# Self-attention tail: last probability pair transposed on TensorE, with position-bias sums and weight splits rescheduled

A Trainium2 kernel in raw Bass, reviewed for correctness before it was run.

## The reference

~~~python
import numpy as np
import jax
import jax.numpy as jnp
def _softmax(x, axis=-1):
    return jax.nn.softmax(x, axis=axis)
def _gelu(x):
    return jax.nn.gelu(x, approximate=True)
def _silu(x):
    return jax.nn.silu(x)
def _sigmoid(x):
    return jax.nn.sigmoid(x)
def _layernorm(x, axis=-1, eps=1e-05):
    m = jnp.mean(x, axis=axis, keepdims=True)
    v = jnp.var(x, axis=axis, keepdims=True)
    return (x - m) / jnp.sqrt(v + eps)
def _scatter_add(tgt, idx, src, axis=0):
    return tgt.at[idx].add(src)
def _segment_sum(src, seg, n):
    return jax.ops.segment_sum(src, seg, n)
kernel_name = 'mk_perceiver_d1_seqx_r2_0d6eca'
def setup_inputs(seed: int=0):
    np.random.seed(seed)
    _w = jnp.asarray
    def _rec_inputs():
        import jax
        import jax.numpy as jnp
        _rk = jax.random.key(seed)
        x = 7.22e-05 + 1 * jax.random.normal(jax.random.fold_in(_rk, 1), (1, 256, 512), jnp.float32)
        _lenS = 256 - jax.random.randint(jax.random.fold_in(_rk, 7), (1,), 0, max(1, 256 // 4) + 1, jnp.int32)
        _lenS2 = 25088 - jax.random.randint(jax.random.fold_in(_rk, 8), (1,), 0, max(1, 25088 // 4) + 1, jnp.int32)
        _ctx_1024P = jax.random.normal(jax.random.fold_in(_rk, 11), (1, 16, 512), jnp.float32)
        _ctx_1024c = jax.random.dirichlet(jax.random.fold_in(_rk, 511), 0.3 * jnp.ones((16,), jnp.float32), (1, 25088))
        _ctx_1024t = jnp.einsum('bsk,bkd->bsd', _ctx_1024c, _ctx_1024P)
        _ctx_1024t = _ctx_1024t * jax.lax.rsqrt(jnp.mean(jnp.square(_ctx_1024t)) + 1e-12) * 0.953939
        ctx_1024 = 4.13588e-05 + 0.999923 * (_ctx_1024t + 0.3 * jax.random.normal(jax.random.fold_in(_rk, 611), (1, 25088, 512), jnp.float32))
        return (x, ctx_1024)
    x, ctx_1024 = _rec_inputs()
    def _L0_xattn_setup():
        import jax, jax.numpy as jnp
        import numpy as np
        H = 16
        DK = 64
        D_MODEL = 512
        key = jax.random.key(seed)
        ks = jax.random.split(key, 9)
        B, T, D = (4, 1024, D_MODEL)
        scale = 1.0 / np.sqrt(D)
        return {'Q': jax.random.normal(ks[0], (B, T, D), dtype=jnp.float32), 'K': jax.random.normal(ks[1], (B, T, D), dtype=jnp.float32), 'V': jax.random.normal(ks[2], (B, T, D), dtype=jnp.float32), 'Wq': jax.random.normal(ks[3], (D, D), dtype=jnp.float32) * scale, 'bq': jax.random.normal(ks[4], (D,), dtype=jnp.float32) * scale, 'Wk': jax.random.normal(ks[5], (D, D), dtype=jnp.float32) * scale, 'bk': jax.random.normal(ks[6], (D,), dtype=jnp.float32) * scale, 'Wv': jax.random.normal(ks[7], (D, D), dtype=jnp.float32) * scale, 'bv': jax.random.normal(ks[8], (D,), dtype=jnp.float32) * scale}
    _L0_xattn_all = _L0_xattn_setup()
    _L0_xattn_in = {k: v for k, v in _L0_xattn_all.items() if k in ('Wq', 'bq', 'Wk', 'bk', 'Wv', 'bv')}
    del _L0_xattn_all
    def _L0_attn_setup():
        import jax, jax.numpy as jnp
        import numpy as np
        B, L, D = (2, 1024, 512)
        H, K = (16, 16)
        HD = D // H
        def tisa_bias(offsets, amplitudes, sharpness, seq_len):
            rel = jnp.arange(-(seq_len - 1), seq_len, dtype=jnp.float32)
            diff = offsets[:, :, None] - rel[None, None, :]
            scores = jnp.sum(amplitudes[:, :, None] * jnp.exp(-jnp.abs(sharpness)[:, :, None] * diff * diff), axis=1)
            i = jnp.arange(seq_len)
            idx = i[:, None] - i[None, :] + (seq_len - 1)
            return scores[:, idx]
        key = jax.random.key(seed)
        k1, k2, k3, k4, k5 = jax.random.split(key, 5)
        x = jax.random.normal(k1, (B, L, D), dtype=jnp.float32)
        w_in = jax.random.normal(k2, (3 * D, D), dtype=jnp.float32) * 0.02
        kernel_offsets = jax.random.normal(k3, (H, K), dtype=jnp.float32) * 20.0
        kernel_amplitudes = 0.1 + 0.01 * jax.random.normal(k4, (H, K), dtype=jnp.float32)
        kernel_sharpness = 0.1 + 0.01 * jax.random.normal(k5, (H, K), dtype=jnp.float32)
        return {'x': x, 'w_in': w_in, 'kernel_offsets': kernel_offsets, 'kernel_amplitudes': kernel_amplitudes, 'kernel_sharpness': kernel_sharpness}
    _L0_attn_all = _L0_attn_setup()
    _L0_attn_in = {k: v for k, v in _L0_attn_all.items() if k in ('w_in', 'kernel_offsets', 'kernel_amplitudes', 'kernel_sharpness')}
    del _L0_attn_all
    def _L0_ffn_setup():
        import jax, jax.numpy as jnp
        import numpy as np
        E = 8
        TOP_K = 2
        DIM = 512
        HID = 1024
        key = jax.random.key(seed)
        k1, k2, k3, k4, k5 = jax.random.split(key, 5)
        s = 0.02
        x = jax.random.normal(k1, (2, 1024, DIM), dtype=jnp.float32)
        Wg = jax.random.normal(k2, (DIM, E), dtype=jnp.float32) * s
        W1 = jax.random.normal(k3, (E, DIM, HID), dtype=jnp.float32) * s
        W2 = jax.random.normal(k4, (E, DIM, HID), dtype=jnp.float32) * s
        W3 = jax.random.normal(k5, (E, HID, DIM), dtype=jnp.float32) * s
        return {'x': x, 'Wg': Wg, 'W1': W1, 'W2': W2, 'W3': W3}
    _L0_ffn_all = _L0_ffn_setup()
    _L0_ffn_in = {k: v for k, v in _L0_ffn_all.items() if k in ('Wg', 'W1', 'W2', 'W3')}
    del _L0_ffn_all
    return {'x': x, 'ctx_1024': ctx_1024, 'L0_xattn_Wq': _L0_xattn_in['Wq'], 'L0_xattn_bq': _L0_xattn_in['bq'], 'L0_xattn_Wk': _L0_xattn_in['Wk'], 'L0_xattn_bk': _L0_xattn_in['bk'], 'L0_xattn_Wv': _L0_xattn_in['Wv'], 'L0_xattn_bv': _L0_xattn_in['bv'], 'L0_attn_w_in': _L0_attn_in['w_in'], 'L0_attn_kernel_offsets': _L0_attn_in['kernel_offsets'], 'L0_attn_kernel_amplitudes': _L0_attn_in['kernel_amplitudes'], 'L0_attn_kernel_sharpness': _L0_attn_in['kernel_sharpness'], 'L0_ffn_Wg': _L0_ffn_in['Wg'], 'L0_ffn_W1': _L0_ffn_in['W1'], 'L0_ffn_W2': _L0_ffn_in['W2'], 'L0_ffn_W3': _L0_ffn_in['W3']}
def reference(x, ctx_1024, L0_xattn_Wq, L0_xattn_bq, L0_xattn_Wk, L0_xattn_bk, L0_xattn_Wv, L0_xattn_bv, L0_attn_w_in, L0_attn_kernel_offsets, L0_attn_kernel_amplitudes, L0_attn_kernel_sharpness, L0_ffn_Wg, L0_ffn_W1, L0_ffn_W2, L0_ffn_W3):
    import jax
    import jax.numpy as jnp
    def _L0_xattn_ref(Q, K, V, Wq, bq, Wk, bk, Wv, bv):
        import jax, jax.numpy as jnp
        import numpy as np
        H = 16
        DK = 64
        D_MODEL = 512
        B = Q.shape[0]
        def proj(x, W, b):
            y = jnp.einsum('btd,ed->bte', x, W) + b
            return y.reshape(B, -1, H, DK).transpose(0, 2, 1, 3)
        q = proj(Q, Wq, bq)
        k = proj(K, Wk, bk)
        v = proj(V, Wv, bv)
        scores = jnp.einsum('bhqd,bhkd->bhqk', q, k) / jnp.sqrt(jnp.float32(DK))
        attn = jax.nn.softmax(scores, axis=-1)
        out = jnp.einsum('bhqk,bhkd->bhqd', attn, v)
        return out.transpose(0, 2, 1, 3).reshape(B, -1, D_MODEL)
    def _L0_attn_ref(x, w_in, kernel_offsets, kernel_amplitudes, kernel_sharpness):
        import jax, jax.numpy as jnp
        import numpy as np
        B, L, D = (2, 1024, 512)
        H, K = (16, 16)
        HD = D // H
        def tisa_bias(offsets, amplitudes, sharpness, seq_len):
            rel = jnp.arange(-(seq_len - 1), seq_len, dtype=jnp.float32)
            diff = offsets[:, :, None] - rel[None, None, :]
            scores = jnp.sum(amplitudes[:, :, None] * jnp.exp(-jnp.abs(sharpness)[:, :, None] * diff * diff), axis=1)
            i = jnp.arange(seq_len)
            idx = i[:, None] - i[None, :] + (seq_len - 1)
            return scores[:, idx]
        b, l, d = x.shape
        proj = jnp.einsum('bld,ed->ble', x, w_in)
        k_, v_, q_ = (proj[..., :d], proj[..., d:2 * d], proj[..., 2 * d:])
        def heads(t):
            return t.reshape(b, l, H, HD).transpose(0, 2, 1, 3)
        q, k, v = (heads(q_), heads(k_), heads(v_))
        bias = tisa_bias(kernel_offsets, kernel_amplitudes, kernel_sharpness, l)
        scale = 1.0 / np.sqrt(HD).astype(np.float32)
        logits = jnp.einsum('bhld,bhmd->bhlm', q, k) * scale + bias[None]
        attn = jax.nn.softmax(logits, axis=-1)
        out = jnp.einsum('bhlm,bhmd->bhld', attn, v)
        return out.transpose(0, 2, 1, 3).reshape(b, l, d)
    def _L0_ffn_ref(x, Wg, W1, W2, W3):
        import jax, jax.numpy as jnp
        import numpy as np
        E = 8
        TOP_K = 2
        DIM = 512
        HID = 1024
        B, T, C = x.shape
        xf = x.reshape(-1, C)
        logits = xf @ Wg
        top_w, top_i = jax.lax.top_k(logits, TOP_K)
        top_w = jax.nn.softmax(top_w, axis=-1)
        one_hot = jax.nn.one_hot(top_i, E, dtype=xf.dtype)
        combine = jnp.einsum('nk,nke->ne', top_w, one_hot)
        h = jnp.einsum('nc,ech->enh', xf, W1)
        g = jnp.einsum('nc,ech->enh', xf, W2)
        y = jnp.einsum('enh,ehc->enc', jax.nn.silu(h) * g, W3)
        out = jnp.einsum('enc,ne->nc', y, combine)
        return out.reshape(B, T, C)
    x = x + _L0_xattn_ref(_layernorm(x, axis=-1), ctx_1024, ctx_1024, L0_xattn_Wq, L0_xattn_bq, L0_xattn_Wk, L0_xattn_bk, L0_xattn_Wv, L0_xattn_bv)
    x = x + _L0_attn_ref(_layernorm(x, axis=-1), L0_attn_w_in, L0_attn_kernel_offsets, L0_attn_kernel_amplitudes, L0_attn_kernel_sharpness)
    x = x + _L0_ffn_ref(_layernorm(x, axis=-1), L0_ffn_Wg, L0_ffn_W1, L0_ffn_W2, L0_ffn_W3)
    return x
_drawn_inputs = setup_inputs
def setup_inputs(seed=0):
    import zlib
    import numpy as np
    out = dict(_drawn_inputs(seed))
    spreads = {}
    factors = {'L0_xattn_bq': 6.398,
     'L0_xattn_bk': 64.0,
     'L0_attn_kernel_offsets': 63.53,
     'L0_attn_kernel_amplitudes': 64.0,
     'L0_attn_kernel_sharpness': 64.0}
    for name, (base, spread) in spreads.items():
        noise = np.random.default_rng([zlib.crc32(name.encode()), seed]).standard_normal(out[name].shape)
        drawn = base * np.exp(spread * noise) if base else spread * noise
        out[name] = jnp.asarray(drawn.astype(out[name].dtype))
    for name, factor in factors.items():
        out[name] = (out[name] * factor).astype(out[name].dtype)
    return out
~~~

## The kernel before

This version passed the check below.

Parts that the change does not touch are left out, as marked.

~~~python
import math
from contextlib import ExitStack
import concourse.bass as bass
from concourse import mybir
ALU = mybir.AluOpType
ACT = mybir.ActivationFunctionType
F16 = mybir.dt.float16
F32 = mybir.dt.float32
I32 = mybir.dt.int32
AX = mybir.AxisListType.X
P = 128
D = 512
DT = D // P
T = 256
S = 25088
CH = 512
NCH = S // CH
HC = CH // 2
NB = 8
DK = 64
W_SCALE = 16.0
Q_SCALE = 4.0
P_SCALE = 4096.0
Q, K, V = range(3)
P_SHIFT = math.log(P_SCALE)
A_SCALE = 16.0
LOGIT_SCALE = 1.0 / (W_SCALE * Q_SCALE * DK ** 0.5)
N_START = 1e30
NG = NB // 2
PV_LAG = 2
UNITS = 7
QUARTER = 256
EPS = 1e-5
H2 = 16
HD = D // H2
K2 = 16
E = 8
HID = 1024
PIECE = 256
NPC = HID // PIECE
NJ = E * NPC
FW_SCALE = 32.0
LAST = NCH - 1
HH_SCALE = 64.0
NR = E - 1
CAPS = [min(T, (2 * T // (j + 1) + 1) // 2 * 2) for j in range(NR)]
WT_SCALE = 2.0 ** 23
Y_SCALE = 16.0
SLOTS = 6
PARTS_AT = (1, 1, 2, 1, 2, 2, 3, 2, 2, 1, 2, 2, 2, 2, 2, 2, 2, 2, 2, 2, 2, 2, 2, 2, 2, 2, 2, 2, 2, 2, 2, 2, 3, 3, 3, 3, 3, 3, 3, 3, 2, 2, 2,
            0, 0, 0, 0, 0)
EARLY = 5
# ... lines 53 to 58 left out
ORDER = (None, 0, 6, 2, 5, 3, 4, 1)
# ... lines 60 to 82 left out
NSTEP = first_step(E)
SPARSE = [q for q in range(E) if not dense(q)]
RTILES = [(q, o, min(P, columns(q) - o)) for q in SPARSE for o in range(0, columns(q), P)]
SINGLES = [q for q in range(E) if columns(q) <= P]
XG = sum(columns(q) for q in SPARSE)
# ... lines 88 to 91 left out
def layer(nc, x, ctxt, wq, wk, wv, bv, cols, w_in_dram, wg, w1, w2, w3, out):
    with ExitStack() as ctx:
        def sb(name, shape, dt, stack=ctx):
            return stack.enter_context(nc.sbuf_tensor(name, shape, dt))
        def psum(name, banks):
            return ctx.enter_context(nc.psum_tensor(name, [P, banks, 512], F32))
        def sem(name):
            return ctx.enter_context(nc.semaphore(name))
        tisa_dram = nc.dram_tensor("tisa_scores", (H2, 2, T), F32, kind="Internal")
# ... lines 101 to 202 left out
        iota1 = sb("iota1", [P, T], F32)
        ident_s = sb("ident_s", [P, P], F16)
        all_s = sb("all_s", [P, P], F16)
        earlier_s = sb("earlier_s", [P, P], F16)
# ... lines 207 to 211 left out
        def y_out(q, i):
            b = y_banks(q)[i]
            return ps_o[:, b, :] if b < 2 else ps_proj[:, b, :]
        def lanes(t, n):
            q = pos_of(n)
            if paired(q):
                return t.rearrange("p (u c) -> p u c", u=2)[:, :, 0:columns(q)]
            return t[:, 0:columns(q)]
        ps_proj, ps_s, ps_o = psum("ps_proj", 4), psum("ps_s", 2), psum("ps_o", 2)
        turned_p = [sem(f"turned_p{g}") for g in range(NG)]
        wg_high, wg_low = sem("wg_high"), sem("wg_low")
# ... lines 223 to 229 left out
        w_in_high, w_in_low = [sem(f"w_in_high{i}") for i in range(3)], [sem(f"w_in_low{i}") for i in range(3)]
        turned2 = [sem(f"turned2{i}") for i in range(4)]
        piece_loaded, out_stored = [sem(f"piece_loaded{i}") for i in range(4)], sem("out_stored")
        pool_step, ident_ready, sel_ready = sem("pool_step"), sem("ident_ready"), sem("sel_ready")
# ... lines 234 to 240 left out
        q_done, q_ready, w_high, w_split = sem("q_done"), sem("q_ready"), sem("w_high"), sem("w_split")
        state_ready, bias_ready = sem("state_ready"), sem("bias_ready")
        ctx_high, ctx_low = sem("ctx_high"), sem("ctx_low")
        t_sum, t_high, s_sum = sem("t_sum"), sem("t_high"), [sem("s_sum0"), sem("s_sum1")]
        unit_done, seeded, m5_done, u4_done, c22_done = sem("unit_done"), sem("seeded"), sem("m5_done"), sem("u4_done"), sem("c22_done")
        block_high, block_low = sem("block_high"), sem("block_low")
        s_done, cmax_done, nmax_done, exp_done = sem("s_done"), sem("cmax_done"), sem("nmax_done"), sem("exp_done")
        p_high, p_low, pv_done = sem("p_high"), sem("p_low"), sem("pv_done")
        dmax_done, alpha_done, scaled, added = sem("dmax_done"), sem("alpha_done"), sem("scaled"), sem("added")
        l_step = sem("l_step")
        stream_ready = sem("stream_ready")
        kq_done, kq_high, kq_low = sem("kq_done"), sem("kq_high"), sem("kq_low")
        v2_done, v2_high, v2_low = sem("v2_done"), sem("v2_high"), sem("v2_low")
        s2_done, logit_done, max2_done, nmax2_done, exp2_done = (sem("s2_done"), sem("logit_done"), sem("max2_done"), sem("nmax2_done"),
                                                                 sem("exp2_done"))
        p2_high, p2_low, pv2_done, ones_ready = sem("p2_high"), sem("p2_low"), sem("pv2_done"), sem("ones_ready")
        gate_done, gate_diff, gate_exp, x_high, x_split = sem("gate_done"), sem("gate_diff"), sem("gate_exp"), sem("x_high"), sem("x_split")
        piece_high, piece_low, piece_low_p = sem("piece_high"), sem("piece_low"), sem("piece_low_p")
        scaled_p = sem("scaled_p")
        const_ready, chosen_ready, counted, which_ready = sem("const_ready"), sem("chosen_ready"), sem("counted"), sem("which_ready")
        xt_done, picked, weight_split = sem("xt_done"), sem("picked"), sem("weight_split")
        gathered, gat_high, gat_low = sem("gathered"), sem("gat_high"), sem("gat_low")
        y_high, scattered, stream_step = sem("y_high"), sem("scattered"), sem("stream_step")
        hg_done, silu_done, hh_done, hh_high, hh_low = sem("hg_done"), sem("silu_done"), sem("hh_done"), sem("hh_high"), sem("hh_low")
        y_done, first_half, combined = sem("y_done"), sem("first_half"), sem("combined")
        LOOP_END = NCH - 5
        CROSS_PV = NG * NCH
        def score_banks(c, g):
            if isinstance(c, int) and c == LAST and g == 3:
                return ps_proj[:, 0:2, :]
            return (ps_s[:, :, :], ps_o[:, :, :])[g % 2]
        def out_bank(c, half):
            return ps_o[:, 0, :] if isinstance(c, int) and c == LAST and half else ps_proj[:, 3, :]
        KQ_BANK = (ps_o[:, 0, :], ps_o[:, 1, :], ps_s[:, 0, :], ps_s[:, 1, :])
        PAIRS = H2 // 2
# ... lines 276 to 282 left out
        PLAIN = ((0, 3), (1, 2))
# ... lines 284 to 288 left out
        def half_bank(n):
            return ps_proj[:, n, :].rearrange("p (t k) -> p t k", t=2)
        block = ctx.enter_context(nc.Block())
        def cross_steps(eng, step):
# ... lines 293 to 313 left out
        def _(sp):
# ... lines 315 to 361 left out
            def load_piece(i, src=None):
                for n, w in enumerate((w1, w2, w3)):
                    a = w[i] if src is None else w[bass.ds(src, 1)].rearrange("a p c -> p (a c)")
                    sp.dma_start(wst[:, i, n, :], a).then_inc(piece_loaded[i], 16)
            load_piece(0)
            load_piece(1)
            sp.dma_start(wg_sb[:, :, :], wg).then_inc(wg_loaded, 16)
            def turn_p2(p):
                if p >= 4:
                    sp.wait_ge(pv2_done, 2 * (p - 3))
                elif p >= 2:
                    sp.wait_ge(v2_done, 2)
                for k, split in enumerate((p2_high, p2_low)):
                    sp.wait_ge(split, p + 1)
                    sp.dma_start_transpose(pt2_s[:, p % 4, k, :, :], p2_s[:, p % 2, k, :]).then_inc(turned2[p % 4], 16)
            for p in range(PAIRS):
                turn_p2(p)
            for i in range(2, 4):
                load_piece(i)
            sp.wait_ge(which_ready, 1)
            for q in range(1, E):
                expert = sp.value_load(whichi[0:1, ORDER[q]:ORDER[q] + 1], min_val=1, max_val=E - 1)
                for i in range(NPC):
                    old = NPC * (q - 1) + i
                    sp.wait_ge(piece_low, lows_through(old, 2, False))
                    if lows_through(old, 2, True):
                        sp.wait_ge(piece_low_p, lows_through(old, 2, True))
                    load_piece(i, expert * NPC + i)
            for r in range(2):
                sp.wait_ge(stream_step, 2 * sum(dense(q) for q in range(E)) + 1 + r)
                sp.dma_start(out.rearrange("a (t r) d -> t (a r) d", r=2)[:, r, :], stream[:, r, :]).then_inc(out_stored, 16)
            sp.wait_ge(out_stored, 32)
        @block.gpsimd
        def _(pool):
# ... lines 396 to 537 left out
            for e in range(E):
                pool.memset(expert_c[:, :, e:e + 1], float(e))
                ins = pool.memset(tie_c[:, e:e + 1], float(E - 1 - e) if e else -1e5)
            ins.then_inc(const_ready, 1)
            for p in range(PAIRS):
                half = slice(2 * (p % 2), 2 * (p % 2) + 2)
                pool.wait_ge(p2_high, p + 1)
                pool.tensor_tensor(out=p2_s[:, p % 2, 1, :], in0=prob2[:, half, :].rearrange("p h c -> p (h c)"),
                                   in1=p2_s[:, p % 2, 0, :], op=ALU.subtract).then_inc(p2_low, 1)
            def piece_lows_p(j, n):
                k = lows_through(j, n, True) - 1
# ... lines 549 to 562 left out
        def _(act):
            def root(i):
                act.wait_ge(var_ready, i + 1)
                act.activation(rstd[:, :], rstd[:, :], ACT.Sqrt).then_inc(root_done, 1)
            act.dma_start(cols_sb[:, :], cols).then_inc(small_loaded, 16)
            act.dma_start(bvb[:, :], bv.partition_broadcast(P)).then_inc(small_loaded, 16)
            def ctx_highs(k, odd, half):
                if half == 0:
                    act.wait_ge(ctx_loaded[odd], 8 * k + (16 - 8 * odd))
                    act.activation(ctx_s[odd][0][:, 0:2, :, :].rearrange("p b t k -> p (b t) k"), ctx_f[odd][:, :, 0:QUARTER],
                                   ACT.Copy).then_inc(ctx_high, 1)
                else:
                    act.activation(ctx_s[odd][0][:, 2, :, :], ctx_f[odd][:, 2:4, QUARTER:CH], ACT.Copy).then_inc(ctx_high, 1)
            def sum_highs(k, odd, half):
                act.wait_ge(t_sum, 4 * k - 1 + half)
                act.activation(ctx_s[odd][0][:, 3 + 2 * half:5 + 2 * half, :, :], t_f[:, 2 * half:2 * half + 2, :, :],
                               ACT.Copy).then_inc(t_high, 1)
            def weight_high(m, half):
                w, high = w_f[1 + m], (wk_s, wv_s)[m][0]
# ... lines 582 to 585 left out
                if half == 0:
                    act.activation(high[:, 0, :, :], w[:, 0:2, 0:QUARTER], ACT.Copy, scale=W_SCALE).then_inc(w_high, 1)
                    act.activation(a21_s(m, 0), w[:, 0:2, QUARTER:D], ACT.Copy, scale=W_SCALE).then_inc(w_high, 1)
                else:
                    for t in range(2):
# ... lines 591 to 623 left out
            def copy_m5(k, h):
                g = 2 * k + h
                act.wait_ge(unit_done, units_through(g) + 2)
                if not isinstance(k, int) or g >= 3:
                    act.wait_ge(c22_done, g - 2)
                act.activation(m5_f[:, :, :], half_bank(bank(h, 2)), ACT.Copy).then_inc(m5_done, 1)
            def block_highs(k, h, which, odd):
                role, i, j = which
# ... lines 632 to 662 left out
            def p_highs(c, g):
                act.wait_ge(exp_done, NG * c + g + 1)
                fc, fg = back(c, g, 2)
                if exists(fc, 0):
                    act.wait_ge(turned_p[fg], 32 * fc + 32)
                act.activation(p_s[:, g % 2, 0, :], prob[:, g % 2, :], ACT.Copy, scale=P_SCALE).then_inc(p_high, 1)
            def w_in_highs(i, half):
                rows = slice(2 * half, 2 * half + 2)
                if i == V:
                    act.wait_ge(w_in_loaded[V], 16)
                    act.activation(w_in_s[V][0][:, rows, :], w_in_f[V][:, rows, :], ACT.Copy, scale=FW_SCALE).then_inc(w_in_high[V], 1)
                else:
                    act.wait_ge(w_in_scaled[i], half + 1)
                    act.activation(w_in_s[i][0][:, rows, :], w_in_f[i][:, rows, :], ACT.Copy).then_inc(w_in_high[i], 1)
            def tisa_args():
                act.wait_ge(tisa_cols, 2)
# ... lines 679 to 749 left out
            for i in (Q, V):
                for half in range(2):
                    w_in_highs(i, half)
            root(1)
            def x_highs(i):
                for r in range(2):
                    act.wait_ge(ln_turned, 2 * i + r + 1)
                    act.activation(x_s[0][:, :, r * P:(r + 1) * P], ps_s[:, r, :].rearrange("p (t c) -> p t c", t=DT),
                                   ACT.Copy).then_inc(x_high, 1)
            def kq_highs(e):
                act.wait_ge(kq_done, e + 1)
                act.activation(kq_s[0][:, e, :, :].rearrange("p i c -> p (i c)"), KQ_BANK[e], ACT.Copy,
                               scale=A_SCALE / FW_SCALE).then_inc(kq_high, 1)
            def v2_highs(r):
                act.wait_ge(v2_done, r + 1)
                act.activation(v2_s[0][:, r * D:(r + 1) * D], ps_o[:, r, :], ACT.Copy, scale=A_SCALE / FW_SCALE).then_inc(v2_high, 1)
            def exps2(p):
                if p == 0:
# ... lines 768 to 772 left out
                if p >= 2:
                    act.wait_ge(p2_low, p - 1)
                act.wait_ge(nmax2_done, p + 1)
                for j in range(2):
# ... lines 777 to 781 left out
            def p2_highs(p):
                act.wait_ge(exp2_done, p + 1)
                if p >= 2:
                    act.wait_ge(turned2[(p - 2) % 4], 32 * ((p - 2) // 4) + 32)
                act.activation(p2_s[:, p % 2, 0, :], prob2[:, 2 * (p % 2):2 * (p % 2) + 2, :].rearrange("p h c -> p (h c)"),
                               ACT.Copy).then_inc(p2_high, 1)
            def piece_highs(j, n):
                if n == 0:
                    act.wait_ge(piece_loaded[j % 4], 48 * (j // 4) + 48)
                if j >= SLOTS:
                    if n < 2:
                        act.wait_ge(hg_done, last_of_piece(j - SLOTS) + 1)
                    else:
                        act.wait_ge(y_done, last_of_piece(j - SLOTS) + 1)
                act.activation(weights(0, j)[:, n, :], wst[:, j % 4, n, :], ACT.Copy, scale=FW_SCALE).then_inc(piece_high, 1)
            x_highs(1)
            kq_highs(0)
            kq_highs(1)
            for p in range(PAIRS):
                exps2(p)
                if p == 2:
                    v2_highs(1)
                p2_highs(p)
                if p == 1:
                    kq_highs(2)
                    v2_highs(0)
                if p == 2:
                    kq_highs(3)
            for n in range(3):
                piece_highs(0, n)
            act.wait_ge(wg_loaded, 16)
            act.activation(wg_s[0][:, :, :], wg_sb[:, :, :], ACT.Copy, scale=FW_SCALE).then_inc(wg_high, 1)
            for n in range(EARLY - 3):
                piece_highs(1, n)
            root(2)
            x_highs(2)
            act.wait_ge(gate_diff, 1)
            act.activation(gone[:, 5, :], gone[:, 4, :], ACT.Exp, scale=1.0 / FW_SCALE).then_inc(gate_exp, 1)
            def take_gathered(k):
                q, o, w = RTILES[k]
                at = gathered_at(q) + o
                act.wait_ge(gathered, k + 1)
                act.activation(xg_s[0][:, :, at:at + w], ps_proj[:, 2, :].rearrange("p (t c) -> p t c", t=DT)[:, :, 0:w], ACT.Copy)
                act.activation(place[:, k, :], ps_s[:, 0, 0:T], ACT.Copy).then_inc(gat_high, 1)
            def y_highs(q):
                act.wait_ge(y_done, first_step(q + 1))
                for i in range(row_tiles(q)):
                    k = tile_of(q, i)
                    if k >= 2:
                        act.wait_ge(scattered, k - 1)
                    act.activation(y_s[0][:, k % 2, :], y_out(q, i), ACT.Copy,
                                   scale=wslot[:, k:k + 1]).then_inc(y_high, 1)
            for n in range(NSTEP):
                act.wait_ge(hg_done, n + 1)
                if n >= 2:
                    act.wait_ge(hh_done, n - 1)
                act.activation(lanes(act_sb[:, n % 2, :], n), lanes(ps_proj[:, n % 2, 0:T], n), ACT.Silu,
                               scale=1.0 / FW_SCALE).then_inc(silu_done, 1)
                parts = parts_of(n)
                for j, p in parts[0:1]:
                    piece_highs(j, p)
                act.wait_ge(hh_done, n + 1)
                act.activation(lanes(hh_s[0][:, n % 4, :], n), lanes(hh[:, n % 2, :], n), ACT.Copy).then_inc(hh_high, 1)
                if 0 <= n - first_step(1) < len(RTILES):
                    take_gathered(n - first_step(1))
# ... lines 847 to 850 left out
                for j, p in parts[1:]:
                    piece_highs(j, p)
        @block.vector
        def _(dve):
# ... lines 855 to 933 left out
            def bias_row(r):
                dve.tensor_tensor(xb[:, r, :], stream[:, r, :], bvb[:, :], ALU.add)
            def tisa_scores():
                dve.wait_ge(tisa_summed, 1)
                dve.tensor_copy(reli[0:H2, :].bitcast(F32), ps_proj[0:H2, 2, :]).then_inc(tisa_out, 1)
            def split_q(half):
                dve.wait_ge(q_done, half + 1)
# ... lines 941 to 1049 left out
                    if strassen:
                        block_lows(c + 1, h, C12, 1 - odd)
                    if strassen:
                        block_lows(c + 1, h, C22, 1 - odd)
                    if isinstance(c, int) and (c, h) == (0, 0):
                        weight_sum_lows(1, (1,))
                    if isinstance(c, int) and c == LOOP_END:
                        if h == 0:
                            tisa_columns()
                        bias_row(h)
            def last_step():
                block_lows(LAST, 1, C21, LAST % 2)
                maxima(LAST, 0, LAST % 2)
                add_o(LAST - 1, 0)
                maxima(LAST, 1, LAST % 2)
                p_lows(LAST, 0)
                maxima(LAST, 2, LAST % 2)
                add_o(LAST - 1, 1)
                p_lows(LAST, 1)
                maxima(LAST, 3, LAST % 2)
                tisa_scores()
                last_base(0)
                p_lows(LAST, 2)
                p_lows(LAST, 3)
                last_o(0)
                last_base(1)
                link(last_o(1))
            for half in range(2):
                weight_low(0, half)
                first_low(half)
            dve.wait_ge(small_loaded, 32)
# ... lines 1081 to 1113 left out
            def logits(p):
# ... lines 1115 to 1120 left out
                for j in range(2):
                    h, slot = 2 * p + j, 2 * (p % 2) + j
                    bias = bass.AP(tisa, h * 3 * P + 2 * P - 1, [[H2 * 3 * P, P], [P, 2], [-1, 2 * P]])
                    ins = dve.scalar_tensor_tensor(out=logit[:, slot, :].rearrange("p (r k) -> p r k", r=2),
                                                   in0=ps_proj[:, slot, :].rearrange("p (r k) -> p r k", r=2),
                                                   scalar=float(HD) ** -0.5 / A_SCALE ** 2, in1=bias, op0=ALU.mult, op1=ALU.add)
                ins.then_inc(logit_done, 1)
                dve.wait_ge(logit_done, p + 1)
                dve.tensor_reduce(nmax2[:, 0, p % 2, :], logit[:, slots, :].rearrange("p h (r k) -> p (h r) k", r=2), AX, ALU.max,
                                  negate=True).then_inc(max2_done, 1)
            def attended(half):
                cols = slice(half * QUARTER, (half + 1) * QUARTER)
# ... lines 1133 to 1140 left out
                return stats(stream, half)
            def piece_lows(j, n):
                dve.wait_ge(piece_high, 3 * j + n + 1)
                dve.scalar_tensor_tensor(out=weights(1, j)[:, n, :], in0=wst[:, j % 4, n, :], scalar=FW_SCALE,
                                         in1=weights(0, j)[:, n, :], op0=ALU.mult, op1=ALU.subtract).then_inc(piece_low, 1)
            x_lows(1)
            w_in_lows(V, 0)
            w_in_lows(V, 1)
            kq_lows(0)
            for p in range(PAIRS):
                logits(p)
                if p == 0:
                    kq_lows(1)
                if p == 2:
                    kq_lows(2)
                    v2_lows(0)
                if p == 3:
                    v2_lows(1)
                    kq_lows(3)
            attended(0)
            for n in range(3):
                piece_lows(0, n)
            dve.wait_ge(wg_high, 1)
            dve.scalar_tensor_tensor(out=wg_s[1][:, :, :], in0=wg_sb[:, :, :], scalar=FW_SCALE, in1=wg_s[0][:, :, :],
                                     op0=ALU.mult, op1=ALU.subtract).then_inc(wg_low, 1)
            piece_lows(1, 0)
            link(attended(1))
            normalised(stream)
            x_lows(2)
            g0, rank, eq, first, rest, eq2, second = (gate[:, i, :, :] for i in range(7))
            m1, m2, c1, c2, diff, ex, den, wt1 = (gone[:, i, :] for i in range(8))
            def spread(v):
                return v.unsqueeze(2).to_broadcast([P, 2, E])
            def route():
                dve.wait_ge(gate_done, 1)
                link(dve.tensor_copy(g0, ps_s[:, 0, 0:2 * E].rearrange("p (r e) -> p r e", r=2)))
                link(dve.tensor_reduce(m1, g0, AX, ALU.max))
                link(dve.tensor_tensor(eq, g0, spread(m1), ALU.is_equal))
                link(dve.tensor_tensor(eq, eq, rank, ALU.mult))
                link(dve.tensor_reduce(c1, eq, AX, ALU.max))
                link(dve.tensor_tensor(first, eq, spread(c1), ALU.is_equal))
                link(dve.scalar_tensor_tensor(out=rest, in0=first, scalar=-1e30, in1=g0, op0=ALU.mult, op1=ALU.add))
                link(dve.tensor_reduce(m2, rest, AX, ALU.max))
                dve.tensor_tensor(diff, m2, m1, ALU.subtract).then_inc(gate_diff, 1)
                link(dve.tensor_tensor(eq2, rest, spread(m2), ALU.is_equal))
# ... lines 1186 to 1191 left out
            def experts_by_rank():
# ... lines 1193 to 1195 left out
                link(dve.tensor_tensor(total, cnt[:, 0, 0, :], cnt[:, 0, 1, :], ALU.add))
                dve.wait_ge(const_ready, 1)
                link(dve.scalar_tensor_tensor(out=key, in0=total, scalar=float(E), in1=tie_c[:, :], op0=ALU.mult, op1=ALU.add))
                link(dve.tensor_tensor(above[:, :, :], key.unsqueeze(1).to_broadcast([P, E, E]),
# ... lines 1200 to 1237 left out
            def take_gathered(k):
                q, o, w = RTILES[k]
                at = gathered_at(q) + o
                dve.wait_ge(gathered, k + 1)
                dve.tensor_copy(xg_s[1][:, :, at:at + w], ps_proj[:, 3, :].rearrange("p (t c) -> p t c", t=DT)[:, :, 0:w])
                dve.tensor_scalar(wslot[:, k:k + 1], ps_s[:, 1, 0:1], Y_SCALE / WT_SCALE, None, ALU.mult).then_inc(gat_low, 1)
            def take_y(q):
# ... lines 1245 to 1262 left out
                        k = tile_of(q, i)
                        dve.wait_ge(y_high, k + 1)
                        dve.scalar_tensor_tensor(out=y_s[1][:, k % 2, :], in0=bank, scalar=wslot[:, k:k + 1],
                                                 in1=y_s[0][:, k % 2, :], op0=ALU.mult, op1=ALU.subtract).then_inc(combined, 1)
            def take_scattered():
                dve.wait_ge(scattered, len(RTILES))
                for r in range(2):
                    dve.wait_ge(stream_step, taken[0] - 1)
                    taken[0] += 1
                    dve.scalar_tensor_tensor(out=stream[:, r, :], in0=ps_s[:, r, :], scalar=1.0 / Y_SCALE, in1=stream[:, r, :],
                                             op0=ALU.mult, op1=ALU.add).then_inc(stream_step, 1)
            taken = [0]
            for e in range(E):
                dve.memset(gate[:, 1, :, e:e + 1], float(E - e))
            route()
            for n in range(NSTEP + 2):
                if n < NSTEP:
                    dve.wait_ge(silu_done, n + 1)
                    if n >= 2:
                        dve.wait_ge(hh_low, n - 1)
                    dve.scalar_tensor_tensor(out=lanes(hh[:, n % 2, :], n), in0=lanes(ps_proj[:, n % 2, T:2 * T], n),
                                             scalar=HH_SCALE / FW_SCALE, in1=lanes(act_sb[:, n % 2, :], n), op0=ALU.mult,
                                             op1=ALU.mult).then_inc(hh_done, 1)
                    for j, p in parts_of(n)[0:1]:
                        piece_lows(j, p)
                    dve.wait_ge(hh_high, n + 1)
                    dve.tensor_tensor(lanes(hh_s[1][:, n % 4, :], n), lanes(hh[:, n % 2, :], n), lanes(hh_s[0][:, n % 4, :], n),
                                      ALU.subtract).then_inc(hh_low, 1)
                    if 0 <= n - first_step(1) < len(RTILES):
                        take_gathered(n - first_step(1))
                for q in ends_at(n - 2):
                    take_y(q)
                if n < NSTEP:
                    for j, p in parts_of(n)[1:]:
                        piece_lows(j, p)
                if n == 0:
                    experts_by_rank()
# ... lines 1300 to 1313 left out
        def _(pe):
            THREE = ((0, 0), (1, 0), (0, 1))
# ... lines 1316 to 1321 left out
            pe.wait_ge(ident_ready, 1)
            def tisa_scores():
                pe.wait_ge(sel_ready, 2)
                pe.wait_ge(tisa_exp, 2)
                for g in range(2):
                    ins = pe.matmul(ps_proj[0:H2, 2, :], tsel[:, g, :], tisa_e[:, g, :], start=(g == 0), stop=(g == 1))
                ins.then_inc(tisa_summed, 1)
            def project_q():
# ... lines 1330 to 1454 left out
                        vc, vg = back(c, 2 * h + half, PV_LAG)
                        if exists(vc, 0):
                            weigh(vc, vg, odd if 2 * h + half >= PV_LAG else 1 - odd)
                    units(M1)
                    if exists(c, 0):
                        scores(c, 2 * h, odd)
                        scores(c, 2 * h + 1, odd)
                    units(M5, M6, M2)
                    weighted(0)
                    weighted(1)
                    units(M7, M3, M4)
            def last_step():
                odd = LAST % 2
                scores(LAST, 0, odd)
                scores(LAST, 1, odd)
                weigh(LAST - 1, 2, 1 - odd)
                scores(LAST, 2, odd)
                weigh(LAST - 1, 3, 1 - odd)
                scores(LAST, 3, odd)
                tisa_scores()
                for g in range(NG):
                    weigh(LAST, g, odd)
            plain_k()
            plain_v(0)
            plain_v(1)
            turn(0)
            plain_v(2)
            project_q()
            plain_v(3)
            cross_steps(pe, lambda c, odd: None if not after(c, 0) or isinstance(c, int) and c > LAST
                        else last_step() if isinstance(c, int) and c == LAST else step(c, odd))
            def keep_busy(count):
                for _ in range(count):
                    pe.matmul(ps_proj[:, 0, :], w_in_s[K][0][:, 0, 0:P], w_in_s[K][0][:, 1, :], start=True, stop=True)
            pe.wait_ge(w_in_low[K], 2)
            keep_busy(8)
# ... lines 1491 to 1510 left out
                        ins = pe.matmul(ps_o[:, r, :], x_s[a][:, t, r * P:(r + 1) * P], w_in_s[V][b][:, t, :],
                                        start=(t == 0 and k == 0), stop=(t == DT - 1 and k == 2))
                ins.then_inc(v2_done, 1)
            def scores2(e):
                pe.wait_ge(kq_low, e + 1)
                if e:
                    pe.wait_ge(logit_done, 2 * e)
                for r in range(2):
                    for n, (a, b) in enumerate(THREE):
                        for j in range(4):
                            rows = slice(HD * j, HD * j + HD)
                            ins = pe.matmul(ps_proj[:, j, r * T:(r + 1) * T], kq_s[a][rows, e, 1, r * P:(r + 1) * P],
                                            kq_s[b][rows, e, 0, :], start=(n == 0), stop=(n == 2))
                ins.then_inc(s2_done, 1)
            def weigh2(p):
                pe.wait_ge(turned2[p % 4], 32 * (p // 4) + 32)
                if p == 0:
                    pe.wait_ge(v2_low, 2)
                    pe.wait_ge(ones_ready, 1)
                if p % 4 == 0:
                    pe.wait_ge(kq_low, 3 + p // 4)
                for j in range(2):
                    g = 2 * p + j
                    for r in range(2):
                        col = 8 * r + g % 8
                        for s in range(2):
                            for a in range(2):
                                pe.matmul(ps_o[:, g // 8, col:col + 1], pt2_s[:, p % 4, a, 4 * j + 2 * r + s, :], ones[:, :],
                                          start=(s == 0 and a == 0), stop=(s == 1 and a == 1))
                        for s in range(2):
                            for n, (a, b) in enumerate(THREE):
                                col = r * QUARTER + (g % 8) * HD
                                ins = pe.matmul(ps_s[:, g // 8, col:col + HD], pt2_s[:, p % 4, a, 4 * j + 2 * r + s, :],
                                                v2_s[b][:, s * D + g * HD:s * D + (g + 1) * HD],
                                                start=(s == 0 and n == 0), stop=(s == 1 and n == 2))
                    ins.then_inc(pv2_done, 1)
            project_kq(0)
            project_kq(1, (K,))
            scores2(0)
            project_kq(1, (Q,))
            project_kq(2)
            project_v2(0)
            scores2(1)
            project_v2(1)
            project_kq(3)
            weigh2(0)
            scores2(2)
            weigh2(1)
            weigh2(2)
            scores2(3)
            for p in range(3, PAIRS):
                weigh2(p)
            pe.wait_ge(logit_done, PAIRS)
            keep_busy(9)
            turn(2)
            keep_busy(6)
            pe.wait_ge(x_split, 4)
            def route():
                pe.wait_ge(wg_low, 1)
                for r in range(2):
                    for t in range(DT):
                        for k, (a, b) in enumerate(THREE):
                            ins = pe.matmul(ps_s[:, 0, r * E:(r + 1) * E], x_s[a][:, t, r * P:(r + 1) * P], wg_s[b][:, t, :],
                                            start=(t == 0 and k == 0), stop=(t == DT - 1 and k == 2))
                ins.then_inc(gate_done, 1)
            def count():
                pe.wait_ge(chosen_ready, 1)
                pe.wait_ge(const_ready, 1)
                for i, m in enumerate((all_s, earlier_s)):
                    ins = pe.matmul(ps_s[:, 0, 32 + 2 * E * i:32 + 2 * E * (i + 1)], m[:, :],
                                    chosen[:, :, :].rearrange("p r e -> p (r e)"), start=True, stop=True)
                ins.then_inc(counted, 1)
            def gather(k):
# ... lines 1584 to 1591 left out
                for a in range(2):
                    for t in range(DT):
                        for r in range(2):
                            pe.matmul(ps_proj[:, 2 + a, t * P:t * P + w], xt_s[a][:, r, t * P:(t + 1) * P], pick[:, k, r, 0:w],
                                      start=(r == 0), stop=(r == 1))
                for r in range(2):
                    pe.matmul(ps_s[:, 0, r * P:(r + 1) * P], pick[:, k, r, :], ident_s[:, :], start=True, stop=True)
                for i, (r, a) in enumerate(((0, 0), (0, 1), (1, 0), (1, 1))):
                    ins = pe.matmul(ps_s[:, 1, 0:1], pick[:, k, r, :], comb_s[a][:, r, ORDER[q]:ORDER[q] + 1],
                                    start=(i == 0), stop=(i == 3))
                ins.then_inc(gathered, 1)
            def hidden(n):
                q, j = pos_of(n), piece_of(n)
                w = columns(q)
                pe.wait_ge(piece_low, lows_through(j, 1, False))
                if lows_through(j, 1, True):
                    pe.wait_ge(piece_low_p, lows_through(j, 1, True))
                if n >= 2:
                    pe.wait_ge(hh_done, n - 1)
# ... lines 1611 to 1662 left out
def kernel(x, ctx_1024, L0_xattn_Wq, L0_xattn_bq, L0_xattn_Wk, L0_xattn_bk, L0_xattn_Wv, L0_xattn_bv, L0_attn_w_in,
# ... lines 1664 to 1687 left out
    for name, a in arrays.items():
        data[name + "_dram"] = np.ascontiguousarray(a)
        aps.append(nc.dram_tensor(name + "_dram", a.shape, F32, kind="ExternalInput").ap())
    aps.append(nc.dram_tensor("out_dram", (1, T, D), F32, kind="ExternalOutput").ap())
# ... lines 1692 to 1694 left out
~~~

## The change

The last of the eight head pairs no longer goes through the transposing DMA. TensorE transposes its high and low halves against the identity into the four `ps_proj` banks, and ScalarE copies them into `pt2_s`, so the end of self-attention avoids the DMA latency. The first expert's weight splits, the gate weights and the third layernorm root are reordered around these copies. The position-bias sums are also issued earlier in the last cross-attention step, so that their result is ready sooner.

~~~diff
--- before.py
+++ after.py
@@ -252,8 +252,9 @@
         kq_done, kq_high, kq_low = sem("kq_done"), sem("kq_high"), sem("kq_low")
         v2_done, v2_high, v2_low = sem("v2_done"), sem("v2_high"), sem("v2_low")
         s2_done, logit_done, max2_done, nmax2_done, exp2_done = (sem("s2_done"), sem("logit_done"), sem("max2_done"), sem("nmax2_done"),
                                                                  sem("exp2_done"))
+        p2_turned, p2_taken = sem("p2_turned"), sem("p2_taken")
         p2_high, p2_low, pv2_done, ones_ready = sem("p2_high"), sem("p2_low"), sem("pv2_done"), sem("ones_ready")
         gate_done, gate_diff, gate_exp, x_high, x_split = sem("gate_done"), sem("gate_diff"), sem("gate_exp"), sem("x_high"), sem("x_split")
         piece_high, piece_low, piece_low_p = sem("piece_high"), sem("piece_low"), sem("piece_low_p")
         scaled_p = sem("scaled_p")
@@ -373,9 +374,9 @@
                     sp.wait_ge(v2_done, 2)
                 for k, split in enumerate((p2_high, p2_low)):
                     sp.wait_ge(split, p + 1)
                     sp.dma_start_transpose(pt2_s[:, p % 4, k, :, :], p2_s[:, p % 2, k, :]).then_inc(turned2[p % 4], 16)
-            for p in range(PAIRS):
+            for p in range(PAIRS - 1):
                 turn_p2(p)
             for i in range(2, 4):
                 load_piece(i)
             sp.wait_ge(which_ready, 1)
@@ -793,8 +794,12 @@
                         act.wait_ge(hg_done, last_of_piece(j - SLOTS) + 1)
                     else:
                         act.wait_ge(y_done, last_of_piece(j - SLOTS) + 1)
                 act.activation(weights(0, j)[:, n, :], wst[:, j % 4, n, :], ACT.Copy, scale=FW_SCALE).then_inc(piece_high, 1)
+            def take_turned(k):
+                act.wait_ge(p2_turned, k + 1)
+                act.activation(pt2_s[:, (PAIRS - 1) % 4, k, :, :], ps_proj[:, 2 * k:2 * k + 2, :].rearrange("p b (i c) -> p (b i) c", i=4),
+                               ACT.Copy).then_inc(p2_taken, 1)
             x_highs(1)
             kq_highs(0)
             kq_highs(1)
             for p in range(PAIRS):
@@ -806,15 +811,18 @@
                     kq_highs(2)
                     v2_highs(0)
                 if p == 2:
                     kq_highs(3)
-            for n in range(3):
-                piece_highs(0, n)
+            piece_highs(0, 0)
+            take_turned(0)
             act.wait_ge(wg_loaded, 16)
             act.activation(wg_s[0][:, :, :], wg_sb[:, :, :], ACT.Copy, scale=FW_SCALE).then_inc(wg_high, 1)
+            piece_highs(0, 1)
+            take_turned(1)
+            piece_highs(0, 2)
+            root(2)
             for n in range(EARLY - 3):
                 piece_highs(1, n)
-            root(2)
             x_highs(2)
             act.wait_ge(gate_diff, 1)
             act.activation(gone[:, 5, :], gone[:, 4, :], ACT.Exp, scale=1.0 / FW_SCALE).then_inc(gate_exp, 1)
             def take_gathered(k):
@@ -1061,8 +1069,9 @@
                 block_lows(LAST, 1, C21, LAST % 2)
                 maxima(LAST, 0, LAST % 2)
                 add_o(LAST - 1, 0)
                 maxima(LAST, 1, LAST % 2)
+                tisa_scores()
                 p_lows(LAST, 0)
                 maxima(LAST, 2, LAST % 2)
                 add_o(LAST - 1, 1)
                 p_lows(LAST, 1)
@@ -1157,17 +1166,17 @@
                 if p == 3:
                     v2_lows(1)
                     kq_lows(3)
             attended(0)
-            for n in range(3):
-                piece_lows(0, n)
+            piece_lows(0, 0)
+            piece_lows(0, 1)
             dve.wait_ge(wg_high, 1)
             dve.scalar_tensor_tensor(out=wg_s[1][:, :, :], in0=wg_sb[:, :, :], scalar=FW_SCALE, in1=wg_s[0][:, :, :],
                                      op0=ALU.mult, op1=ALU.subtract).then_inc(wg_low, 1)
-            piece_lows(1, 0)
             link(attended(1))
             normalised(stream)
             x_lows(2)
+            piece_lows(0, 2)
             g0, rank, eq, first, rest, eq2, second = (gate[:, i, :, :] for i in range(7))
             m1, m2, c1, c2, diff, ex, den, wt1 = (gone[:, i, :] for i in range(8))
             def spread(v):
                 return v.unsqueeze(2).to_broadcast([P, 2, E])
@@ -1274,8 +1283,9 @@
             taken = [0]
             for e in range(E):
                 dve.memset(gate[:, 1, :, e:e + 1], float(E - e))
             route()
+            piece_lows(1, 0)
             for n in range(NSTEP + 2):
                 if n < NSTEP:
                     dve.wait_ge(silu_done, n + 1)
                     if n >= 2:
@@ -1466,8 +1476,9 @@
             def last_step():
                 odd = LAST % 2
                 scores(LAST, 0, odd)
                 scores(LAST, 1, odd)
+                tisa_scores()
                 weigh(LAST - 1, 2, 1 - odd)
                 scores(LAST, 2, odd)
                 weigh(LAST - 1, 3, 1 - odd)
                 scores(LAST, 3, odd)
@@ -1522,9 +1533,12 @@
                             ins = pe.matmul(ps_proj[:, j, r * T:(r + 1) * T], kq_s[a][rows, e, 1, r * P:(r + 1) * P],
                                             kq_s[b][rows, e, 0, :], start=(n == 0), stop=(n == 2))
                 ins.then_inc(s2_done, 1)
             def weigh2(p):
-                pe.wait_ge(turned2[p % 4], 32 * (p // 4) + 32)
+                if p == PAIRS - 1:
+                    pe.wait_ge(p2_taken, 2)
+                else:
+                    pe.wait_ge(turned2[p % 4], 32 * (p // 4) + 32)
                 if p == 0:
                     pe.wait_ge(v2_low, 2)
                     pe.wait_ge(ones_ready, 1)
                 if p % 4 == 0:
@@ -1543,8 +1557,18 @@
                                 ins = pe.matmul(ps_s[:, g // 8, col:col + HD], pt2_s[:, p % 4, a, 4 * j + 2 * r + s, :],
                                                 v2_s[b][:, s * D + g * HD:s * D + (g + 1) * HD],
                                                 start=(s == 0 and n == 0), stop=(s == 1 and n == 2))
                     ins.then_inc(pv2_done, 1)
+            def turn_last(k):
+                p = PAIRS - 1
+                pe.wait_ge((p2_high, p2_low)[k], PAIRS)
+                if k == 0:
+                    pe.wait_ge(logit_done, PAIRS)
+                    pe.wait_ge(const_ready, 1)
+                for i in range(8):
+                    ins = pe.matmul(ps_proj[:, 2 * k + i // 4, (i % 4) * P:(i % 4 + 1) * P], p2_s[:, p % 2, k, i * P:(i + 1) * P],
+                                    ident_s[:, :], start=True, stop=True)
+                ins.then_inc(p2_turned, 1)
             project_kq(0)
             project_kq(1, (K,))
             scores2(0)
             project_kq(1, (Q,))
@@ -1557,10 +1581,14 @@
             scores2(2)
             weigh2(1)
             weigh2(2)
             scores2(3)
-            for p in range(3, PAIRS):
+            for p in range(3, PAIRS - 2):
                 weigh2(p)
+            turn_last(0)
+            weigh2(PAIRS - 2)
+            turn_last(1)
+            weigh2(PAIRS - 1)
             pe.wait_ge(logit_done, PAIRS)
             keep_busy(9)
             turn(2)
             keep_busy(6)
~~~

## The check

The check is the build for the chip, then a run in the instruction-level simulator with its race detector on. The run must end, and the outputs must be finite and agree with the reference within bounds. The ways it can end:

A. it passes
B. a data race: two accesses to the same memory (SBUF, PSUM or DRAM) that nothing orders, a PSUM bank conflict among them
C. a semaphore race: a wait that different increments can meet, or an increment or clear that is not ordered with a wait and can change what the wait sees
D. deadlock or hang: instructions wait on each other for ever, whether the build finds the cycle, the simulator stops, or the run times out
E. NaN or inf turns up in an output or on the way
F. wrong values: finite, but they differ from the reference by more than the check allows
G. a read of memory that was never written or still holds another tile's data, or an access out of bounds
H. the build refuses the kernel: no space, an operand or instruction that the hardware rules do not allow, or a check of the builder such as low-precision accumulation
I. the chip stops the program with an error

## The review, before the run

**Position-bias sums (least trusted).** Both `last_step` functions gain a `tisa_scores()` call, and neither diff hunk removes the old one. The hunk offsets confirm this. On VectorE the offset grows from 8 to 9 and the next hunk starts at 9. On TensorE it grows from 10 to 11 and the next hunk starts at 11. The old calls, after `maxima(LAST, 3, ...)` and after `scores(LAST, 3, odd)`, are still there, so each engine runs the function twice.

Neither body is written for a second call:
- TensorE writes `ps_proj[0:H2, 2, :]` and increments `tisa_summed`. It waits only on `sel_ready` and `tisa_exp`, which are already met, and never on `tisa_out`.
- VectorE does `dve.wait_ge(tisa_summed, 1)`, then copies bank 2 into `reli`.

Trace of the second round:
- TensorE: `scores(LAST, 3)`, second sum (`tisa_summed` goes 1 to 2), then `weigh(LAST, 0..3)`.
- VectorE: `maxima(LAST, 3)`, a wait for 1 that the first sum already met, then the second copy.
- The `maxima(LAST, 3)` wait covers `scores(LAST, 3)`, which TensorE issues before the second sum. The PV results that would cover that sum are needed only later, in `last_o`.
- So the second matmul write and the second VectorE read of bank 2 are unordered.

The first copy against the second sum is no better:
- The first copy follows `maxima(LAST, 1)` on VectorE.
- Before its second sum TensorE does `weigh(LAST-1, 2)`, `scores(LAST, 2)`, `weigh(LAST-1, 3)` and `scores(LAST, 3)`.
- Their natural dependencies are `add_o(LAST-1, 0)`, the transposed probabilities of `LAST-1`, the exponentials of earlier groups and the earlier block splits. All of these precede or bypass the first copy.

The PSUM page of the Trainium skill says a TensorE write and a VectorE access to one bank and quadrant must be ordered by a semaphore. Equal values in both rounds do not excuse the conflict.

`reli` is exposed too. `tisa_out` reaches 1 after the first copy, so a store to `tisa_scores` DRAM that waits for 1 may still be reading `reli` when the second copy overwrites it. That consumer is not shown.

**Semaphore reading.** `tisa_summed` is incremented by TensorE alone, in order. The stale threshold is therefore missing data ordering, not an ambiguous set of increments.

**Earlier first sum.** Bank 2 held Strassen products. Whether their last readers finish before `scores(LAST, 1)`, and whether `tisa_exp` reaches 2 without later TensorE work, depends on omitted lines. The first is another possible race, the second a small deadlock risk.

**Transpose banks: safe.** `turn_last(0)` waits `logit_done` 8, so all `ps_proj` score readers are finished. k = 0 uses banks 0–1 and k = 1 uses banks 2–3. `keep_busy(9)` rewrites bank 0 only after `weigh2(7)` has waited `p2_taken` 2.

**`pt2_s` slot 3: safe.** Pair 3's reads precede `turn_last(0)` in TensorE order, and ScalarE writes only after `p2_turned`.

**Layout: safe.** Eight 128-column blocks fill two banks in order. The regrouping to `(b i) c` matches the `[P, 8, P]` destination. The operands are fp16 with an fp32 PSUM output and nothing accumulates, so repeated `start=True` is harmless. `ident_s` is assumed to be set before `const_ready`.

**Counts: safe.** `p2_turned` and `p2_taken` each reach 2. `turned2[3]` now stops at 32, and `weigh2(7)` no longer asks for 64. The latest visible ScalarE wait, from `p2_highs(7)`, is on `turned2[1]`.

**Reordered weight splits: no cycle found.** `take_turned(0)` needs `weigh2(5)`, and `take_turned(1)` needs `weigh2(6)` and the Pool low half. Neither needs later VectorE work. `root(2)` follows both copies, so `attended(1)` can finish. The low splits keep the order 0.0, 0.1, 0.2, 1.0, and `gate_done` does not need the delayed ones.

**Resources and numerics.** Two more semaphores are a small risk. Transposing fp16 through fp32 PSUM is exact.

Chances: A 4%, B 82%, C 4%, D 5%, E 1%, F 1%, G 1%, H 2%, I 0%.

Forecast: B.

## The result

The version failed with a data race.

~~~text
PsumBankConflict: PSUM bank conflict (core 0): PE WRITE(ps_proj) and the earlier DVE READ(ps_proj) both use PSUM bank 2, partitions 0-31, and nothing orders them: the earlier instruction is DVE instruction #1403 and engine PE is only synchronized with DVE instructions through #1402. Two engines may not access one 2048-byte PSUM bank within the same 32-partition quadrant at the same time, reads included and whether or not their bytes overlap (here partitions 0-15 on DVE and 0-15 on PE): the bank is one single-ported RAM per partition and the hardware does not arbitrate. On trn2 the NEFF runs to completion and NRT reports TRAINIUM_NC_ERROR_TYPE_PSUM_COLLISION (NRT_EXEC_COMPLETED_WITH_ERR, code 1004), a colliding read can return corrupted data and a colliding Activation or DVE write is mostly dropped; measured for every pairing of a PE write, an Activation read or write and a DVE read or write in one block, clean across quadrants and across banks. Order the two with a semaphore wait, or put them on different banks. (neuron-cc's scheduler fences such pairs, in a pass concourse does not run; Tile serializes the accesses to each PSUM bank.)
Prior Instruction I-3572 : DVE TensorCopy wait:S[tisa_summed]>=1 out=[dt.float32@reli_set:[[512, 16], [1, 512]]] in=[dt.float32@ps_proj_set+1024:[[2048, 16], [1, 512]]]  update:S[tisa_out]++1
Current Instruction I-7453 :  PE Matmult wait:S[tisa_exp]>=2 out=[dt.float32@ps_proj_set+1024:[[2048, 16], [1, 512]]] in=[dt.float32@tisa_e_set:[[1024, 128], [1, 512]], dt.float32@tsel_set:[[32, 128], [1, 16]]] start_tensor_calc=True stop_tensor_calc=False tile_size=(128, 32) tile_position=(0, 0) 
~~~

## The repair

A later version passed the same check. Against the failing version:

~~~diff
--- before.py
+++ after.py
@@ -1064,19 +1064,18 @@
                     if isinstance(c, int) and c == LOOP_END:
                         if h == 0:
                             tisa_columns()
                         bias_row(h)
             def last_step():
                 block_lows(LAST, 1, C21, LAST % 2)
                 maxima(LAST, 0, LAST % 2)
                 add_o(LAST - 1, 0)
                 maxima(LAST, 1, LAST % 2)
-                tisa_scores()
                 p_lows(LAST, 0)
                 maxima(LAST, 2, LAST % 2)
                 add_o(LAST - 1, 1)
                 p_lows(LAST, 1)
                 maxima(LAST, 3, LAST % 2)
                 tisa_scores()
                 last_base(0)
                 p_lows(LAST, 2)
                 p_lows(LAST, 3)
@@ -1471,19 +1470,18 @@
                         scores(c, 2 * h + 1, odd)
                     units(M5, M6, M2)
                     weighted(0)
                     weighted(1)
                     units(M7, M3, M4)
             def last_step():
                 odd = LAST % 2
                 scores(LAST, 0, odd)
                 scores(LAST, 1, odd)
-                tisa_scores()
                 weigh(LAST - 1, 2, 1 - odd)
                 scores(LAST, 2, odd)
                 weigh(LAST - 1, 3, 1 - odd)
                 scores(LAST, 3, odd)
                 tisa_scores()
                 for g in range(NG):
                     weigh(LAST, g, odd)
             plain_k()
             plain_v(0)
~~~

## Which parts matter

Each of these was run through the same check:

- only the part of the repair at lines 1073 to 1073 (from `tisa_scores()`) of the failing version: failed with a data race ("PsumBankConflict: PSUM bank conflict (core 0): DVE READ(ps_proj) and the earlier PE WRITE(ps_proj) both use PSUM bank 2, partitions 0-31, and nothing orders them: the earlier instruction is PE instruction #15244 and engine DVE is only synchronized with PE instructions through #15242. Two engines may not access one 2048-byte PSUM bank within the same 32-partition quadrant at the same time, reads included and whether or not their bytes overlap (here partitions 0-15 on PE and 0-15 on DVE): the bank is one single-ported RAM per partition and the hardware doe")
- only the part of the repair at lines 1480 to 1480 (from `tisa_scores()`) of the failing version: passed the check

## Why

**The fault.** The change adds a `tisa_scores()` call to both `last_step` functions and leaves the old ones in place. TensorE therefore sums into `ps_proj[0:H2, 2, :]` twice, and VectorE copies that region to `reli` twice. The handshake was written for one round:

- TensorE waits on `pe.wait_ge(sel_ready, 2)` and `pe.wait_ge(tisa_exp, 2)`, both already met by the second call. Nothing there waits for VectorE's copy.
- VectorE waits on `dve.wait_ge(tisa_summed, 1)`. The first sum meets it for good.

**How the message comes about.**

1. TensorE issues the first sum after `scores(LAST, 1, odd)`, and `tisa_summed` reaches 1.
2. After `maxima(LAST, 1, LAST % 2)` VectorE makes its first copy out of bank 2.
3. TensorE continues through `weigh(LAST - 1, 2, 1 - odd)`, `scores(LAST, 2, odd)`, `weigh(LAST - 1, 3, 1 - odd)` and `scores(LAST, 3, odd)`, then writes bank 2 again.

The report names a `TensorCopy` with `wait:S[tisa_summed]>=1` as the earlier access. The later one is a `Matmult` with `wait:S[tisa_exp]>=2` and `stop_tensor_calc=False`, the `g == 0` matmul.

That matmul must belong to the second sum, because no copy can run before the first sum ends. The copy is very probably the first one. TensorE knows VectorE through #1402, the instruction just before the copy. For the second copy that point would lie at or after `maxima(LAST, 3, ...)`. TensorE has no wait after `scores(LAST, 3, odd)` from which it could learn of that work.

**What removes it.** The runs of parts decide:

- Removing only TensorE's added call (line 1480) passed. One sum remains, after `scores(LAST, 3, odd)`. VectorE's first copy waits for it and the second follows in VectorE's order, so no second sum is left to meet an unordered copy. This is a cure: the unordered write no longer exists.
- Removing only VectorE's added call (line 1073) failed, with the roles swapped. The remaining copy comes after the second sum in the simulated order. Its wait for 1 was met by the first sum, and VectorE is "only synchronized with PE instructions through #15242" while the write is #15244.

The removal at line 1073 is thus neither enough nor needed for this check. It does drop a redundant copy and a second `tisa_out` increment. Without it VectorE would also wait for the late sum before `p_lows(LAST, 0)`.

The full repair restores both `last_step` functions to their earlier form and gives up the early sum. The TensorE transposes, `take_turned`, the two new semaphores and the moved weight splits all stay in the passing version, so they have nothing to do with the failure.

**Not settled.** Keeping the early pair and deleting the old one would also leave one sum and one copy (not run). Whether the early sum is ordered after the earlier readers of bank 2 is not proved; the failing runs reported other pairs. Nor is it shown what orders a reader of `reli` against a second copy. The run with two copies passed, so nothing was reported there.

## On a chip

The fault could do harm on a chip: the PSUM page of the Trainium skill says that a TensorE write overlapping a VectorE read in one bank and quadrant ends with status 1004 and mostly gives the reader wrong data. By the code, a copy falling between the `g == 0` and `g == 1` matmuls of the second sum would also take only half of it. Whether the two really overlap in time on silicon is not shown.

## The review in hindsight

The forecast was right, and the deciding step was to use the hunk offsets: each `last_step` grew by one line while no old call was deleted, so "each engine runs the function twice". It then compared the second round's waits with values already reached, and found that TensorE "waits only on `sel_ready` and `tisa_exp`, which are already met, and never on `tisa_out`".

Both pairs it named appear in the runs. "The first copy against the second sum" fits the failing version's report, and the second sum against the remaining copy is what failed when only VectorE's call was removed.

Two side suspicions were not borne out. The `reli` exposure produced no report in the run that kept two copies, and the early first sum was not the access reported in either failing run. Both were stated as depending on omitted lines, so they are not errors of reasoning.

One thing left unsaid is that the two added calls carry unequal weight. With a single sum, a second copy is ordered by the same wait, so TensorE's duplicate alone made the race; the run of that part shows it.

## What to carry to other kernels

When a call is moved earlier, check that the old call is gone on every engine that has a half of the handshake. On a semaphore that is not cleared between rounds, a wait that the first round met stays met and orders nothing in the second; a second producer pass into the same buffer has to be ordered after the consumer's read, and the second read after the second pass. A second write of the same values into a PSUM bank is still a conflict if nothing orders it against a reader of the same quadrant on another engine, because PSUM access has to be ordered per bank and 32-partition quadrant.
